# A change to a kernel

A Trainium2 kernel in raw Bass. Each change is traced through the code before it is run; then its result is given, and at the end why.

## The inputs

From the reference program:

~~~python
kernel_name = 'mk_flamingo_gated_d2_seqx_r4_67ae4e'
~~~

The reference program's inputs, by name, type and shape:

~~~text
x: float32 [16, 128, 256]
ctx_1024: float32 [16, 128, 256]
mask_BxS_ik0: int32 [16, 128]
g_xattn: float32 [2]
g_ffn: float32 [2]
L0_xattn_Wq: float32 [256, 256]
L0_xattn_bq: float32 [256]
L0_xattn_Wk: float32 [256, 256]
L0_xattn_bk: float32 [256]
L0_xattn_Wv: float32 [256, 256]
L0_xattn_bv: float32 [256]
L0_xattn_Wo: float32 [256, 256]
L0_xattn_bo: float32 [256]
L0_ffn_Wg: float32 [16, 256]
L0_ffn_W1: float32 [16, 256, 256]
L0_ffn_W2: float32 [16, 128, 256]
L0_ffn_Ws1: float32 [256, 512]
L0_ffn_Ws2: float32 [256, 256]
L1_xattn_Wq: float32 [256, 256]
L1_xattn_bq: float32 [256]
L1_xattn_Wk: float32 [256, 256]
L1_xattn_bk: float32 [256]
L1_xattn_Wv: float32 [256, 256]
L1_xattn_bv: float32 [256]
L1_xattn_Wo: float32 [256, 256]
L1_xattn_bo: float32 [256]
L1_ffn_router_w: float32 [256, 8]
L1_ffn_router_b: float32 [8]
L1_ffn_W1: float32 [8, 256, 1024]
L1_ffn_b1: float32 [8, 1024]
L1_ffn_W2: float32 [8, 1024, 256]
L1_ffn_b2: float32 [8, 256]
~~~

## The kernel

This version passes the check below. Parts that the changes do not touch are left out, as marked.

~~~python
from contextlib import ExitStack
import concourse.bass as bass
from concourse import mybir
F32 = mybir.dt.float32
BF16 = mybir.dt.bfloat16
I32 = mybir.dt.int32
U16 = mybir.dt.uint16
ALU = mybir.AluOpType
ACT = mybir.ActivationFunctionType
AX = mybir.AxisListType
P = 128
T = 16
D = 256
# ... lines 14 to 21 left out
WORK = 11760
# ... lines 23 to 34 left out
TAG = 4
SLAB = (KT * 2 * F0 + D, F1 + (F1 // P // 2) * D)
class Tile:
    def __init__(self, r, off, unroll=2):
        self.r, self.off, self.unroll = r, off, unroll
    def plus(self, k):
        return Tile(self.r, self.off + k, self.unroll)
    @property
    def v(self):
        return self.unroll * self.r + self.off
    @property
    def par(self):
        return self.off % 2
    @property
    def half(self):
        return self.unroll // 2 * self.r + self.off // 2
    @property
    def quarter(self):
        assert self.unroll == 4
        return self.r + self.off // 4
# ... lines 55 to 58 left out
def need(eng, sem, v):
    if isinstance(v, int) and v <= 0:
        return
    eng.wait_ge(sem, v)
# ... lines 63 to 68 left out
class Experts:
# ... lines 70 to 82 left out
    def last(self, scale, back=1):
        return self.bounded(self.eng.snap(self.kept[back - 1]), scale)
class Gate:
    def __init__(self, eng, passed):
        self.eng, self.passed, self.count, self.trips = eng, passed, 0, 1
    def __call__(self, *waits):
        for sem, v in waits:
            need(self.eng, sem, v)
# ... lines 91 to 94 left out
        if self.count:
            self.eng.wait_ge(self.passed, self.count)
# ... lines 97 to 123 stand in the diff
def tiles(eng, n, first, last, step, gate=None, unroll=2):
    trips = (n - first - last) // unroll
    assert first + unroll * trips + last == n
    for i in range(first):
        step(Tile(0, i, unroll))
    if gate:
        gate.trips = trips
    if trips:
        with eng.Fori(0, trips) as r:
            for i in range(unroll):
                step(Tile(r, first + i, unroll))
    if gate:
        gate.trips = 1
    for i in range(n - last, n):
        step(Tile(0, i, unroll))
def build(nc, A, out):
    with ExitStack() as ctx:
        def sb(name, shape, dt=F32):
            return ctx.enter_context(nc.sbuf_tensor(name, shape, dt))
        def sem(name):
            return ctx.enter_context(nc.semaphore(name))
        def sem2(name):
            return [sem(f"{name}{i}") for i in range(2)]
        bank = [ctx.enter_context(nc.psum_tensor(f"bank{i}", [P, 512], F32)) for i in range(8)]
# ... lines 148 to 191 left out
        work = sb("work", [P, WORK])
        used = [0]
        def part(cols):
            v = work[:, used[0]:used[0] + cols]
            used[0] += cols
# ... lines 197 to 200 left out
        shared_cols = used[0]
# ... lines 202 to 205 left out
        vpad = [part(H // 2 * VB) for _ in range(2)]
        oT = part(KT * P)
# ... lines 208 to 213 stand in the diff
        xs = [v.bitcast(BF16) for v in xs_tagged]
        tags = part(T * TAG).rearrange("p (t k) -> p t k", t=T)
# ... lines 216 to 221 stand in the diff
        rtmp = [part(48 * 16) for _ in range(4)]
        rsmall = part(16 * T)
        used[0] = shared_cols - SLAB[1]
# ... lines 225 to 228 left out
        assert used[0] <= shared_cols
        used[0] = 0
        rows_tagged = [part(2 * (D + TAG)) for _ in range(2)]
# ... lines 232 to 283 left out
        const_in = sem("const_in")
        cf_in, cb_in, stairs_in, gate_in, mask_in = sem("cf_in"), sem("cb_in"), sem("stairs_in"), sem("gate_in"), sem("mask_in")
        wat_in = {n: sem("wat_in_" + n) for n in "qkvo"}
        bv_in = sem("bv_in")
        ctx_in, x_in = sem2("ctx_in"), sem2("x_in")
        stage_in = sem2("stage_in")
        sw_in = sem("sw_in")
        zero_set, zero_out = sem("zero_set"), sem("zero_out")
        set_ok, half_set = sem("set_ok"), sem("half_set")
        ones_ok = sem("ones_ok")
        st_ok, mv_ok, ve_ok, rstd_ok, xn_ok, pe_T, xnT_ok = (
            sem2(s) for s in ("st_ok", "mv_ok", "ve_ok", "rstd_ok", "xn_ok", "pe_T", "xnT_ok"))
        pe_k, pe_v, pe_q = sem("pe_k"), sem("pe_v"), sem("pe_q")
        k_ok, v_ok, q_ok = sem("k_ok"), sem("v_ok"), sem("q_ok")
        bias_ok, row_ok, qrow_ok = sem("bias_ok"), sem("row_ok"), sem("qrow_ok")
        pe_s, mx_ok, mh_ok, ml_ok, pe_mt, mt_ok = (sem(s) for s in ("pe_s", "mx_ok", "mh_ok", "ml_ok", "pe_mt", "mt_ok"))
        pe_e, exp_ok, pe_pv = sem("pe_e"), sem("exp_ok"), sem("pe_pv")
        ln_ok, rs_ok, o_ok, pe_o, x_ok = (sem(s) for s in ("ln_ok", "rs_ok", "o_ok", "pe_o", "x_ok"))
        hi_ok, lo_ok = sem2("hi_ok"), sem2("lo_ok")
        ahead_in, ahead_hi, ahead_lo = sem("ahead_in"), sem("ahead_hi"), sem("ahead_lo")
        pe_lg, lg_ok, kept_ok, xr_ok, xshi_ok, xs_ok = (
            sem(s) for s in ("pe_lg", "lg_ok", "kept_ok", "xr_ok", "xshi_ok", "xs_ok"))
        dve_link = sem("dve_link")
        picked, both_ok, pe_rank, rank_read, pair_ok = (
            sem(s) for s in ("picked", "both_ok", "pe_rank", "rank_read", "pair_ok"))
        expo_ok, m_ok, slot_ok, tail_ok = (sem(s) for s in ("expo_ok", "m_ok", "slot_ok", "tail_ok"))
        tail_out = sem2("tail_out")
        xthi_ok, xt_ok, index_ok = sem("xthi_ok"), sem("xt_ok"), sem("index_ok")
        scattered = sem2("scattered")
        sh_up, sh_sig, sh_h, sh_hi, sh_lo, sh_dn, sh_x = (
            sem("sh_" + s) for s in ("up", "sig", "h", "hi", "lo", "dn", "x"))
        sws_ok = sem("sws_ok")
        ex = [{s: sem(f"ex{L}_{s}") for s in
               ("rows0", "rows1", "pe_rT", "rT", "up", "upb", "sig", "h", "ha", "hi", "lo", "dn", "y") + (() if L else ("out0", "out1"))}
              for L in range(2)]
        got = sem2("got")
        blank_ok, code_ok, less_ok, fade_ok, tag_ok = (sem(s) for s in ("blank_ok", "code_ok", "less_ok", "fade_ok", "tag_ok"))
        tags_read, same_ok, inverse_ok, weight_ok, scaled = (
            sem(s) for s in ("tags_read", "same_ok", "inverse_ok", "weight_ok", "scaled"))
        added = [sem(f"added{i}") for i in range(4)]
        half_ok, cx_ok = sem("half_ok"), sem("cx_ok")
        now_ok = sem("now_ok")
        b2_in = sem("b2_in")
        stored = sem2("stored")
        gate_sem = {e: sem("gate_" + e) for e in ("act", "dve", "pe", "pool", "sp")}
        def fill_tails(eng, L, first, n, done):
            regs = [eng.alloc_register(f"tail{L}_{first}_{i}") for i in range(4)]
            for e in range(first, first + n, 4):
                eng.reg_load(regs, tail[0:1, e:e + 4])
                for r in regs:
                    after = nc.s_assert_within(eng.snap(r), 0, EXPERTS[L] * REGION - P,
                                               skip_runtime_bounds_check_because="a region has P rows more than tokens")
                    eng.dma_start(xg[L][bass.ds(after, P), :], blank[:].bitcast(I32) if L else zeros).then_inc(done, 16)
        block = ctx.enter_context(nc.Block())
        @block.sync
        def _(sp):
# ... lines 340 to 384 left out
            for L in range(2):
# ... lines 386 to 390 left out
                def attend(t, L=L):
# ... lines 392 to 407 left out
                    sp.dma_start(xg[L][bass.ds(some * t.v + EXPERTS[L] * REGION, some), :],
                                 blank[some * t.par:some * t.par + some, :].bitcast(I32) if L else zeros[0:some, :]).then_inc(zero_out, 16)
# ... lines 410 to 419 left out
                s = ex[L]
                sp.wait_ge(tail_ok, L + 1)
                fill_tails(sp, L, 0, EXPERTS[L] // (1 + L), tail_out[0])
                for o in range(2):
                    sp.wait_ge(scattered[o], 32 * T // 2 * (L + 1))
                sp.wait_ge(tail_out[0], 16 * (EXPERTS[0] + L * EXPERTS[1] // 2))
                if L:
                    sp.wait_ge(tail_out[1], 16 * EXPERTS[1] // 2)
                sp.wait_ge(zero_out, 16 * T * (L + 1))
                sp.wait_ge(slot_ok, L + 1)
                def row_of(J, i, L=L):
                    r = sp.value_load(tile_row[0:1, bass.ds(2 * J.v + i, 1)])
                    return nc.s_assert_within(r, 0, EXPERTS[L] * REGION + (SPARE[L] - 1) * P,
                                              skip_runtime_bounds_check_because="the table is clamped when it is made")
                def load_rows(J, L=L, s=s, row_of=row_of):
# ... lines 435 to 440 left out
                    for i in range(2):
                        sp.dma_start((rows_in if L else rows0)[J.par][:, i, :], xg[L][bass.ds(row_of(J, i), P), :]).then_inc(s[f"rows{J.par}"], 16)
# ... lines 443 to 462 left out
        def _(pool):
            gate = Gate(pool, gate_sem["pool"])
# ... lines 465 to 467 left out
            pool.memset(blank[:, 2 * D:2 * D + 2 * TAG], 0.0).then_inc(half_set, 1)
            pool.wait_ge(half_set, 2)
            def power(w, n):
                need(pool, ve_ok[w], n.v + 1)
                to = column_of(kept_rstd, n) if w else rstd[w][:]
                pool.tensor_tensor(to, vareps[w][:], mhalf[:], ALU.pow).then_inc(rstd_ok[w], 1)
            def split_lo(L, step):
                for tile, half, n in staged(L, step):
                    c = slab_half(L, half)
                    pool.wait_ge(hi_ok[half], n + 1)
                    if L and tile == 7:
                        pool.wait_ge(q_ok, T + T // 2 * (half + 1))
                    pool.tensor_tensor(wlo[L][:, tile, c], stage[:, c], whi[L][:, tile, c], ALU.subtract).then_inc(lo_ok[half], 1)
            def split_ahead(step):
# ... lines 482 to 484 left out
                pool.tensor_tensor(wlo[1][:, tile, c], stage[:, slab_half(1, 1)], whi[1][:, tile, c], ALU.subtract).then_inc(ahead_lo, 1)
            def split_shared(half):
                c = slice(half * NS // 2, (half + 1) * NS // 2)
                pool.wait_ge(sws_ok, 1)
                pool.tensor_tensor(slo[:, c], sstage[:, c], shi[:, c], ALU.subtract).then_inc(sws_ok, 1)
            def fetch(t):
                gate((got[t.par], 32 * t.half), (cx_ok, t.v - 1))
# ... lines 492 to 494 left out
                gate((now_ok, t.v + 1))
                for c in range(2):
                    pool.indirect_dma_start(gathered[t.par][c], None, y,
                                            bass.IndirectOffsetOnAxis(ap=slot_now[:, t.par, c:c + 1], axis=0)).then_inc(got[t.par], 16)
# ... lines 499 to 505 stand in the diff
                pool.tensor_tensor(at(xT, t.v)[:, KT * P:], xnT[2 + t.par], at(xT, t.v)[:, 0:KT * P], ALU.subtract).then_inc(xt_ok, 1)
            def shared_low(t):
                pool.wait_ge(sh_hi, t.v + 1)
                pool.tensor_tensor(sh_hlo[t.par], sh_hid[t.par], sh_hhi[t.par], ALU.subtract).then_inc(sh_lo, 1)
            def scatter(L, t):
                n = t.plus(T * L)
                gate((xs_ok, n.v + 1), (pair_ok, n.half + 1))
                if L:
# ... lines 514 to 520 stand in the diff
                need(pool, s["y"], 2 * J.v + n)
                dst = y.rearrange("(j i p) d -> j p i d", i=2, p=P)[bass.ds(J.v, 1)].rearrange("a p i d -> (a p) i d")
# ... lines 523 to 529 left out
            for L in range(2):
# ... lines 531 to 538 left out
                power(0, Tile(0, T * L))
                if L:
# ... lines 541 to 547 stand in the diff
                            pool.wait_ge(pe_s, 4 * (T * L + t.v) + 1)
                        split_lo(L, t.v - 1)
                        if L == 0 and t.v - 1 in AHEAD:
                            split_ahead(t.v - 1)
# ... lines 552 to 592 stand in the diff
                if L == 0:
                    tiles(pool, SLOT_TILES[0] // 2, 2, 2, store_y)
# ... lines 595 to 598 left out
            gate.close()
        @block.scalar
        def _(act):
            gate = Gate(act, gate_sem["act"])
# ... lines 603 to 610 left out
            def values(L, t):
# ... lines 612 to 616 left out
                act.activation(vpad[t.par].rearrange("p (n c w) -> p n c w", c=3, w=HD)[:, :, 0:3:2, :],
                               bank[6][:, D:2 * D].rearrange("p (n c w) -> p n c w", c=2, w=HD), ACT.Copy).then_inc(v_ok, 1)
            def queries(t):
                need(act, pe_q, t.v + 1)
                need(act, pe_e, 4 * t.v - 4)
                act.activation(qT[t.par], bank[6][:, 0:D], ACT.Copy, scale=1.0 / 4).then_inc(q_ok, 1)
            def xnT_copy(w, L, t):
# ... lines 624 to 628 left out
                if w and L == 0:
                    need(act, xt_ok, t.v - 1)
                    gate((pe_T[1], t.v + 1))
                    act.activation(at(xT, t.v)[:, 0:KT * P], bank[5][:, D:2 * D], ACT.Copy).then_inc(xthi_ok, 1)
# ... lines 633 to 646 stand in the diff
                need(act, pe_e, 4 * n.v)
                act.activation(mT, bank[5][:, D:D + P // 2].bitcast(BF16), ACT.Copy).then_inc(mt_ok, 1)
# ... lines 649 to 670 left out
            def shared_high(t):
                need(act, sh_h, t.v + 1)
                need(act, sh_dn, t.v - 1)
                act.activation(sh_hhi[t.par], sh_hid[t.par], ACT.Copy).then_inc(sh_hi, 1)
# ... lines 675 to 679 left out
            def split_hi(L, tile, half, n):
# ... lines 681 to 685 left out
                act.activation(whi[L][:, tile, c], stage[:, c], ACT.Copy).then_inc(hi_ok[half], 1)
            def split_ahead(step):
                tile, half, k = AHEAD[step]
                act.wait_ge(ahead_in, 16 * (k + 1))
                act.activation(whi[1][:, tile, slab_half(1, half)], stage[:, slab_half(1, 1)], ACT.Copy).then_inc(ahead_hi, 1)
# ... lines 691 to 693 left out
            for L in range(2):
# ... lines 695 to 704 left out
                    queries(Tile(0, 0))
                def fade(k):
# ... lines 707 to 713 stand in the diff
                        xnT_copy(1, L, t.plus(-3))
                    if t.v == T + 1:
                        xnT_copy(1, L, t.plus(-2))
                    if inside(t, 1) and not (L and t.v == 0):
                        keys(L, t.plus(1))
                    if inside(t, 0) and not (L and t.v == 0):
# ... lines 720 to 732 stand in the diff
                            high_rows(L, k)
                    if inside(t, -1) and t.v < T:
                        inverse_sums(L, t.plus(-1))
                    if L == 0 and inside(t, 1):
                        queries(t.plus(1))
                    if inside(t, 0):
# ... lines 739 to 744 stand in the diff
                            if t.v == T - 1 and i == 0:
# ... lines 746 to 751 stand in the diff
                tiles(act, T + LAG, T + LAG, 0, attend, gate)
                if L:
                    act.wait_ge(tail_ok, 2)
                    fill_tails(act, 1, EXPERTS[1] // 2, EXPERTS[1] // 2, tail_out[1])
                if L == 0:
                    for i, pair in enumerate(LEFT):
                        shared(pair)
                        if i == 0:
                            high_rows(L, Tile(0, T - 1))
# ... lines 761 to 766 left out
                def turn(j, s=s, L=L):
                    need(act, s["pe_rT"], j.v + 1)
                    need(act, s["upb" if L else "up"], j.v - 3)
                    act.activation(rowsT[j.off % 4], bank[j.par][:, 0:2 * P].bitcast(BF16), ACT.Copy).then_inc(s["rT"], 1)
                def expert0(j, s=s):
# ... lines 772 to 781 left out
                    act.activation(hid0_hi[q], hid0[q], ACT.Copy).then_inc(s["hi"], 1)
                experts, number = Experts(nc, act, "act_expert", L), []
                def expert1(j, s=s, experts=experts, number=number):
# ... lines 785 to 799 left out
                    act.activation(hid_hi[j.off % 4], hid[j.par], ACT.Copy).then_inc(s["hi"], 1)
# ... lines 801 to 806 left out
        def _(dve):
            gate = Gate(dve, gate_sem["dve"])
# ... lines 809 to 813 left out
            def moments(w, L, t, *waits):
                n = t.plus(T * L)
                gate(*waits)
# ... lines 817 to 821 left out
            def normalise(w, L, t):
# ... lines 823 to 828 left out
                if w:
                    dve.tensor_scalar(column_of(kept_shift, t), meanvar[w][:, 0:1], over, -1.0, ALU.mult,
                                      ALU.mult).then_inc(kept_ok, 1)
            def scores(L, t):
# ... lines 833 to 838 left out
                to = mrow.rearrange("p (i c) -> p i c", i=4)
                need(dve, mx_ok, 4 * n.v + 4)
                need(dve, pe_mt, n.v)
                dve.tensor_scalar(to[:, :, 0:GH], rowmax, -1.0, None, ALU.mult).then_inc(mh_ok, 1)
                need(dve, mh_ok, n.v + 1)
                dve.scalar_tensor_tensor(out=to[:, :, GH:2 * GH], in0=rowmax, scalar=-1.0, in1=to[:, :, 0:GH], op0=ALU.mult,
                                         op1=ALU.subtract).then_inc(ml_ok, 1)
# ... lines 846 to 863 left out
            def bias_high(L, half):
# ... lines 865 to 871 left out
                dve.tensor_tensor(bias32[:, c], bias32[:, c], bias3[:, c], ALU.subtract).then_inc(dve_link, 1)
                links[0] += 1
            def bias_low(L, half):
# ... lines 875 to 878 left out
                link(dve.tensor_tensor(bias32[64:128, c], bias32[64:128, c], bias3[64:128, c], ALU.subtract))
                dve.tensor_copy(bias3[64:128, c], bias32[64:128, c]).then_inc(bias_ok, 1)
            def combine(t):
                need(dve, got[t.par], 32 * (t.half + 1))
                for c, done in enumerate((half_ok, cx_ok)):
                    dve.scalar_tensor_tensor(out=at(x, t.v), in0=gathered[t.par][c], scalar=gsel[:, c, bass.ds(t.v, 1)],
# ... lines 885 to 890 stand in the diff
                need(dve, pe_lg, n.v + 1)
# ... lines 892 to 897 left out
            def choose(L, t, part):
                n, E = t.plus(T * L), EXPERTS[L]
                pair, rest, tmp, ohs, prod, both, m, m3, r = chosen(L)
                oh, at4, rank = ohs[t.v // 2 % 2], t.v % 4, tmp
                if part < 2:
# ... lines 903 to 906 left out
                    if part:
# ... lines 908 to 911 left out
                        if L:
                            dve.tensor_scalar(tags[:, t.v:t.v + 2, 1], m[:, 0, :], -1.0, float(E), ALU.mult, ALU.add)
                            need(dve, fade_ok, t.half)
                            dve.tensor_tensor(less, top[:, :, 1], top[:, :, 0], ALU.subtract).then_inc(less_ok, 1)
                        else:
                            dve.tensor_scalar(best[:, :, t.v:t.v + 2], top[:, :, 0:2].rearrange("p t c -> p c t"), 1.0, None, ALU.mult)
                elif part == 2:
                    need(dve, pe_rank, n.half + 1)
                    link(dve.tensor_tensor(rank, bank[7][:, D + 32:D + 32 + 2 * E].rearrange("p (t e) -> p t e", t=2),
                                           taken[:, 0:E].unsqueeze(1).to_broadcast([P, 2, E]), ALU.add))
                    dve.tensor_tensor(taken[:, 0:E], taken[:, 0:E], bank[7][:, D + 96:D + 96 + E], ALU.add).then_inc(rank_read, 1)
                else:
                    link(dve.tensor_tensor(prod, oh, rank.unsqueeze(1).to_broadcast([P, 2, 2, E]), ALU.mult))
                    link(dve.tensor_reduce(m3, prod, AX.X, ALU.add))
                    for o in range(2):
                        need(dve, scattered[o], 32 * (n.half - 1))
                    dve.tensor_copy(slot_pair[:, :, at4:at4 + 2], m3).then_inc(pair_ok, 1)
                    if L == 0:
                        dve.tensor_scalar(row[:, :, t.v:t.v + 2], m3, 1.0, None, ALU.mult).then_inc(row_ok, 1)
            def shared_h(t):
# ... lines 932 to 934 left out
            def shared_low(t):
                need(dve, sh_hi, t.v + 1)
                dve.tensor_tensor(sh_hlo[t.par], sh_hid[t.par], sh_hhi[t.par], ALU.subtract).then_inc(sh_lo, 1)
# ... lines 938 to 951 left out
            for L in range(2):
# ... lines 953 to 995 left out
                def attend(t, L=L, loaded=loaded):
                    def last(k, *parts):
                        for part in parts:
                            choose(L, Tile(0, k), part)
# ... lines 1000 to 1013 left out
                    if L and inside(t, -1) and t.v < T - 1:
# ... lines 1015 to 1020 stand in the diff
                        moments(1, L, t.plus(-1), (x_ok, t.v + T * L))
                    if L == 0 and t.v == T:
# ... lines 1023 to 1043 stand in the diff
                        logits(L, t.plus(-2))
                    elif t.v == T + 1:
                        last(12, 2, 3)
# ... lines 1047 to 1049 left out
                        last(14, 0, 1)
                    elif t.v == T + 2:
# ... lines 1052 to 1057 stand in the diff
                dve.tensor_copy(tail[:, 0:E], taken[:, 0:E]).then_inc(tail_ok, 1)
                small = [rsmall[:, i * T:(i + 1) * T] for i in range(16)]
                count, whole = small[8][:, 0:E], small[9].bitcast(I32)[:, 0:E]
                link(dve.tensor_tensor(count, taken[:, 0:E], region[:, 0:E], ALU.subtract))
# ... lines 1062 to 1066 left out
                step, a = 1, 0
                while step < E:
                    dve.tensor_copy(ends[1 - a][:, 0:step], ends[a][:, 0:step])
                    link(dve.tensor_tensor(ends[1 - a][:, step:E], ends[a][:, step:E], ends[a][:, 0:E - step], ALU.add))
                    step, a = 2 * step, 1 - a
# ... lines 1072 to 1080 left out
                dve.tensor_scalar(tile_expert[:, 0:nj], te_f, float(E - 1), None, ALU.min)
# ... lines 1082 to 1091 stand in the diff
                    dve.tensor_scalar(tile_code[:], te_f, -1.0, float(E), ALU.mult, ALU.add).then_inc(code_ok, 1)
                def weights_begin(L=L, E=E, small=small):
                    dve.tensor_tensor(small[1], best[:, 1, :], best[:, 0, :], ALU.subtract).then_inc(m_ok, 1)
                    if L == 0:
                        dve.tensor_tensor(rtmp[0][:, 0:T * E].rearrange("p (t e) -> p t e", t=T),
                                          logit.rearrange("p (t e) -> p t e", t=T),
                                          best[:, 0, :].unsqueeze(2).to_broadcast([P, T, E]), ALU.subtract).then_inc(m_ok, 1)
# ... lines 1099 to 1113 left out
                def slots_end(L=L, skip=before_row(3)):
                    link(dve.tensor_reduce(rtmp[0][:, 640:640 + 2 * T], skip, AX.X, ALU.add))
                    dve.tensor_tensor(slot[:].rearrange("p c t -> p (c t)"), row[:].rearrange("p c t -> p (c t)"), rtmp[0][:, 640:640 + 2 * T],
                                      ALU.subtract).then_inc(index_ok, 1)
# ... lines 1118 to 1129 left out
                def result(j, L=L, s=s, number=number):
                    need(dve, s["dn"], j.v + 1)
                    J = j.off % 4 // 2
                    if L == 0:
                        need(dve, s[f"out{J}"], 16 * j.quarter)
                    to = yrow[J][:, j.par, :]
                    if L and isinstance(j.v, int) and j.v == 0:
                        dve.wait_ge(b2_in, 16)
                    if L == 0:
                        dve.tensor_copy(to, bank[6 + j.par][:, 0:D]).then_inc(s["y"], 1)
                    else:
# ... lines 1141 to 1144 left out
                        dve.tensor_scalar(to, yraw[j.par], weight[:, bass.ds(j.v, 1)], tgate[:, 3:4], ALU.mult, ALU.mult).then_inc(scaled, 1)
                def weigh(j, s=s):
                    which, code, fade = (row_tags[j.off // 2 % 2][:, :, k] for k in range(3))
# ... lines 1148 to 1152 left out
                    dve.tensor_scalar(inv, fade, 1.0, None, ALU.add).then_inc(inverse_ok, 1)
                    need(dve, same_ok, j.half + 1)
                    dve.tensor_tensor(weight[:, c], same, fade, ALU.max).then_inc(tags_read, 1)
# ... lines 1156 to 1160 left out
                def expert0(j, s=s, result=result):
# ... lines 1162 to 1171 left out
                    dve.tensor_tensor(hid0_lo[q], hid0[q], hid0_hi[q], ALU.subtract).then_inc(s["lo"], 1)
                def expert1(j, s=s, result=result, experts=experts, number=number):
                    more = not isinstance(j.v, int)
# ... lines 1175 to 1193 left out
                    dve.tensor_tensor(hid_lo[j.off % 4], hid[j.par], hid_hi[j.off % 4], ALU.subtract).then_inc(s["lo"], 1)
# ... lines 1195 to 1208 left out
        def _(pe):
            gate = Gate(pe, gate_sem["pe"])
# ... lines 1211 to 1215 left out
            def proj_k(L, t):
# ... lines 1217 to 1219 left out
                for m in range(KT):
                    to = bank[6][:, m * P:(m + 1) * P]
# ... lines 1222 to 1225 left out
            def proj_v(L, t):
# ... lines 1227 to 1231 left out
                to = bank[6][:, D:2 * D]
# ... lines 1233 to 1235 left out
            def proj_q(L, t):
# ... lines 1237 to 1241 left out
                for m in range(KT):
                    to = bank[6][:, m * P:(m + 1) * P]
# ... lines 1244 to 1312 left out
            def bank7_read(L, residuals, routed, ranked):
                need(pe, x_ok, T * L + residuals)
                need(pe, lg_ok, T * L + routed)
                need(pe, rank_read, T // 2 * L + ranked)
# ... lines 1317 to 1322 left out
            def rank(L, t):
                n, E = t.plus(T * L), EXPERTS[L]
                both = chosen(L)[5]
                need(pe, both_ok, n.half + 1)
                ranks, totals = bank[7][:, D + 32:D + 32 + 2 * E], bank[7][:, D + 96:D + 96 + E]
                pe.matmul(ranks, earlier, both, start=True, stop=False, skip_group_check=True)
                pe.matmul(ranks[:, E:2 * E], onesb, both[:, 0:E], start=False, stop=True, skip_group_check=True)
                pe.matmul(totals, onesb, both[:, 0:E], start=True, stop=False, skip_group_check=True)
                i = pe.matmul(totals, onesb, both[:, E:2 * E], start=False, stop=True, skip_group_check=True)
                i.then_inc(pe_rank, 1)
# ... lines 1333 to 1339 left out
            def idle(n):
                with pe.Fori(0, n):
                    for _ in range(2):
                        pe.matmul(bank[7][:], zeros[:, 0:P], zeros, start=True, stop=True)
# ... lines 1344 to 1374 left out
            for L in range(2):
# ... lines 1376 to 1409 left out
                def attend(t, L=L, late=late):
# ... lines 1411 to 1425 left out
                    if L == 0 and v == T:
# ... lines 1427 to 1433 stand in the diff
                        need(pe, mt_ok, t.plus(T * L).v + 1)
# ... lines 1435 to 1440 left out
                    if v == T - 1:
# ... lines 1442 to 1450 stand in the diff
                    if inside(t, -2) and v < T - 1:
                        need(pe, mt_ok, t.plus(T * L).v + 1)
                        turn_x(1, L, t.plus(-2))
                    if v == T:
# ... lines 1455 to 1457 left out
                        bank7_read(L, T, 14, 6)
                        route(L, t.plus(-2))
                    elif v == T + 1:
                        bank7_read(L, T, 15, 6)
                        rank(L, Tile(0, 12))
# ... lines 1463 to 1468 left out
                    elif v == T + 2:
                        if L == 0:
                            shared(Tile(0, 6))
                        bank7_read(L, T, 16, 7)
                        rank(L, Tile(0, 14))
# ... lines 1474 to 1482 left out
                    pe.wait_ge(sh_x, T)
# ... lines 1484 to 1490 stand in the diff
                    need(pe, s["rT"], j.v - 1)
                    to = bank[j.par][:, 0:2 * P].bitcast(BF16)
                    for c in range(4):
                        i = pe.transpose(to[:, c * P:(c + 1) * P], rows[J][:, j.par, c * P:(c + 1) * P], identb)
# ... lines 1495 to 1499 left out
                def up(e, j, L, m, k, to):
# ... lines 1501 to 1529 left out
                def begin(j, L=L, s=s, turn_rows=turn_rows, experts=experts, number=number, slabs=slabs):
                    more = not isinstance(j.v, int)
# ... lines 1532 to 1555 left out
                def expert0(j, s=s, begin=begin, end=end, up=up, down=down, hidden_ready=hidden_ready, number=number):
                    before = not isinstance(j.v, int) or j.v > 1
# ... lines 1558 to 1570 left out
                def expert1(j, s=s, begin=begin, end=end, up=up, down=down, hidden_ready=hidden_ready, number=number):
                    before = not isinstance(j.v, int) or j.v > 1
# ... lines 1573 to 1611 left out
    for L in range(2):
# ... lines 1613 to 1616 left out
    for L in range(2):
# ... lines 1618 to 1653 left out
~~~

## The check

Each version is built for the chip and then run in the instruction-level simulator with its race detector on. The run must end, and the outputs must be finite and agree with the reference within bounds. A version can fail by a data race, a semaphore race, a deadlock, NaN or inf, wrong values, a read of memory that it has not written, or a refusal by the build. The simulator fills memory that was never written with NaN and refuses most reads of bytes that still belong to an earlier tile.

## Change 1, to the kernel above

~~~diff
--- before.py
+++ after.py
@@ -97,27 +97,33 @@
 def slab_half(L, half):
     return slice(half * SLAB[L] // 2, (half + 1) * SLAB[L] // 2)
 AHEAD = {step: (10 + k // 2, k % 2, k) for k, step in enumerate((0, 1, 2, 3, 4, 8, 9, 10, 11, 12, 13, 14))}
-ALONE = {9: (9, 0, T + 8), 11: (9, 1, T + 8), 13: (7, 0, T + 9), 15: (7, 1, T + 9)}
+ALONE = {6: (6, 0, T + 6), 7: (6, 1, T + 6), 8: (8, 0, T + 7), 9: (8, 1, T + 7), 10: (9, 0, T + 8), 11: (9, 1, T + 8),
+         12: (7, 0, T + 9), 15: (7, 1, T + 9)}
 def staged(L, step):
     if L == 0:
         return [(step, half, step) for half in range(2)]
-    if step < 8:
-        return [(step + step // 7, half, T + step) for half in range(2)]
+    if step < 6:
+        return [(step, half, T + step) for half in range(2)]
     return [ALONE[step]] if step in ALONE else []
 def inside(t, k):
     return not isinstance(t.v, int) or 0 <= t.v + k < T
 def step_is(t, *steps):
     return isinstance(t.v, int) and t.v in steps
-LATE = 14
 ROWS_LAST = {16: (9, 10), 17: (11, 12), 18: (13, 14, 15)}
-def rows_at(t):
+def rows_at(L, t):
+    if L:
+        return [t.plus(-6)] if inside(t, -6) and t.v < T else []
     if t.v in ROWS_LAST:
         return [Tile(0, k) for k in ROWS_LAST[t.v]]
     return [t.plus(-7)] if inside(t, -7) else []
-def rows_sent(t):
+def rows_sent(L, t):
+    if L:
+        return [t.plus(-7)] if inside(t, -7) and t.v < T else []
     if t.v in ROWS_LAST:
-        return ([Tile(0, 8)] if t.v == T else []) + rows_at(t)
+        return ([Tile(0, 8)] if t.v == T else []) + rows_at(L, t)
     return [t.plus(-8)] if inside(t, -8) else []
+def row_buffer(L, t):
+    return 2 + t.par if L and t.v in (10, 11, 14, 15) else t.par
 def pair_of(q):
     return [Tile(0, q), Tile(0, q + 1)]
 LEFT = [[Tile(0, q), Tile(0, q + 1)] for q in range(8, T, 2)]
@@ -208,6 +214,7 @@
         rsum = part(D)
         rowmax = bank[0][:, 0:H].rearrange("p (i c) -> p i c", i=4)
         mT, mrow = (part(P // 2).bitcast(BF16) for _ in range(2))
+        more = [used[0]]
         ygot = [part(D) for _ in range(2)]
         xr = part(D)
         xs_tagged = [part(D + TAG) for _ in range(2)]
@@ -216,6 +223,9 @@
         less = part(2)
         stairs = part(STAIR).bitcast(BF16)
         used[0] -= STAIR
+        more.append(used[0])
+        xs_tagged += [work[:, o:o + D + TAG] for o in more]
+        xs += [v.bitcast(BF16) for v in xs_tagged[2:]]
         gathered = [ygot, [part(D) for _ in range(2)]]
         assert used[0] <= WORK
         used[0] = shared_cols
@@ -499,7 +509,7 @@
             def low_rows(L, t):
                 n = t.plus(T * L)
                 gate((xshi_ok, n.v + 1))
-                pool.tensor_tensor(xs[t.par][:, D:2 * D], xr, xs[t.par][:, 0:D], ALU.subtract).then_inc(xs_ok, 1)
+                pool.tensor_tensor(xs[row_buffer(L, t)][:, D:2 * D], xr, xs[row_buffer(L, t)][:, 0:D], ALU.subtract).then_inc(xs_ok, 1)
             def low_turned(t):
                 need(pool, xnT_ok[1], t.v + 1)
                 gate((xthi_ok, t.v + 1))
@@ -514,7 +524,7 @@
                     pool.wait_ge(tag_ok, t.v + 1)
                 for c in range(2):
                     pool.indirect_dma_start(xg[L], bass.IndirectOffsetOnAxis(ap=slot_pair[:, c, t.v % 4:t.v % 4 + 1], axis=0),
-                                            xs_tagged[t.par].bitcast(I32) if L else xs[t.par][:, 0:2 * D], None).then_inc(scattered[t.par], 16)
+                                            xs_tagged[row_buffer(L, t)].bitcast(I32) if L else xs[t.par][:, 0:2 * D], None).then_inc(scattered[t.par], 16)
             def store_y(J):
                 s = ex[0]
                 n = min(2, RUN_TILES[0] - 2 * J.v) if isinstance(J.v, int) else 2
@@ -541,7 +551,7 @@
                     fetch(Tile(0, 2))
                 power(0, Tile(0, T * L + 1))
                 def attend(t, L=L):
-                    made, sent = rows_at(t), rows_sent(t)
+                    made, sent = rows_at(L, t), rows_sent(L, t)
                     jobs = staged(L, t.v - 1) if 1 <= t.v < T else []
                     if inside(t, -1) and t.v < T:
                         if jobs or L == 0:
@@ -552,41 +562,52 @@
                         if L == 0 and t.v in (6, 7):
                             split_shared(t.v - 6)
                         pool.wait_ge(pe_pv, T * L + t.v)
+                    early = L and inside(t, 3) and not sent and len(jobs) != 1
                     if L and t.v < T:
                         for k in sent:
                             scatter(L, k)
-                    if L and inside(t, 3) and len(jobs) != 1:
+                    if early:
                         fetch(t.plus(3))
                     if inside(t, 2):
                         power(0, t.plus(T * L + 2))
                     if inside(t, -2) and t.v < T:
                         power(1, t.plus(T * L - 2))
+                    if L and t.v == T:
+                        scatter(L, Tile(0, 10))
                     if t.v == T:
                         power(1, t.plus(T * L - 1))
+                    if L and t.v >= T:
+                        for k in {T: (11,), T + 1: (12, 13), T + 2: (14, 15)}[t.v]:
+                            scatter(L, Tile(0, k))
+                        if t.v == T + 2:
+                            split_lo(L, T - 1)
                     if L == 0 and t.v < T:
                         for k in sent:
                             scatter(L, k)
-                    if L and inside(t, 3) and len(jobs) == 1:
+                    if L and inside(t, 3) and not early:
                         fetch(t.plus(3))
                     if t.v < T:
                         for k in made:
                             low_rows(L, k)
                     if t.v == T - 1:
                         power(1, t.plus(T * L - 1))
-                        split_lo(L, t.v)
-                    if t.v == T:
+                        if L:
+                            scatter(L, Tile(0, 9))
+                        else:
+                            split_lo(L, t.v)
+                    if L == 0 and t.v == T:
                         scatter(L, sent[0])
                         low_rows(L, made[0])
                     if L == 0:
                         for k in {T: (13, 14), T + 1: (15,)}.get(t.v, (t.v - 3,)):
                             if 0 <= k < T:
                                 low_turned(Tile(0, k))
-                    if t.v >= T:
+                    if L == 0 and t.v >= T:
                         for i, k in enumerate(made):
-                            if (i or t.v > T) and not (L and k.v >= LATE):
+                            if i or t.v > T:
                                 low_rows(L, k)
                             scatter(L, k)
-                            if L == 0 and t.v == T + 2:
+                            if t.v == T + 2:
                                 for q in LEFT[i] + (LEFT[i + 1] if i == 2 else []):
                                     shared_low(q)
                 tiles(pool, T + LAG, T + LAG, 0, attend, gate)
@@ -633,14 +654,17 @@
                 act.activation(xnT[2 * w + t.par], bank[5][:, w * D:(w + 1) * D], ACT.Copy).then_inc(xnT_ok[w], 1)
             def high_rows(L, t):
                 n = t.plus(T * L)
-                gate((kept_ok, n.v + 1), (xs_ok, n.v), (scattered[t.par], 32 * n.half))
+                before = n.half if L == 0 or t.v < 10 else T // 2 + (t.v - 4) // 2 + 1 if t.v >= 12 else T // 2
+                gate((kept_ok, n.v + 1), (xs_ok, n.v), (scattered[t.par], 32 * before))
+                if L and t.v in (10, 11):
+                    act.wait_ge(cx_ok, T)
                 act.activation(xr, at(x, t.v), ACT.Identity, scale=kept_rstd[:, bass.ds(t.v, 1)],
                                bias=kept_shift[:, bass.ds(t.v, 1)]).then_inc(xr_ok, 1)
                 need(act, xr_ok, n.v + 1)
-                act.activation(xs[t.par][:, 0:D], xr, ACT.Copy).then_inc(xshi_ok, 1)
-                if L:
-                    act.wait_ge(fade_ok, t.half + 1)
-                    act.activation(xs_tagged[t.par][:, D:D + TAG], tags[:, t.v, :], ACT.Copy).then_inc(tag_ok, 1)
+                act.activation(xs[row_buffer(L, t)][:, 0:D], xr, ACT.Copy).then_inc(xshi_ok, 1)
+            def row_tags_in(t):
+                act.wait_ge(fade_ok, t.half + 1)
+                act.activation(xs_tagged[row_buffer(1, t)][:, D:D + TAG], tags[:, t.v, :], ACT.Copy).then_inc(tag_ok, 1)
             def max_copy(L, t):
                 n = t.plus(T * L)
                 need(act, pe_mt, n.v + 1)
@@ -707,7 +731,7 @@
                     need(act, less_ok, k // 2 + 1)
                     act.activation(tags[:, k:k + 2, 2], less, ACT.Exp).then_inc(fade_ok, 1)
                 def attend(t, L=L):
-                    rows = rows_at(t)
+                    rows = rows_at(L, t)
                     if inside(t, 1):
                         xnT_copy(0, L, t.plus(1))
                     if inside(t, -3) and t.v < T + 1:
@@ -720,13 +744,28 @@
                         values(L, t)
                     if L == 0 and t.v == T:
                         shared(pair_of(0))
+                    if L and t.v == T:
+                        high_rows(L, Tile(0, 11))
+                        row_tags_in(Tile(0, 11))
                     if t.v == T:
                         xnT_copy(1, L, t.plus(-2))
-                    if L and t.v >= 7 and (t.v % 2 or t.v >= T):
-                        fade({T: 10, T + 1: 12, T + 2: 14}.get(t.v, t.v - 7))
-                    last = 0 if t.v < T else len(rows) if L else 1
-                    for k in rows[:last]:
-                        high_rows(L, k)
+                    if L and 6 <= t.v < T and t.v % 2 == 0:
+                        fade(t.v - 6)
+                    if L and t.v == T:
+                        high_rows(L, Tile(0, 12))
+                    if L and t.v == T + 1:
+                        fade(12)
+                        row_tags_in(Tile(0, 12))
+                        high_rows(L, Tile(0, 13))
+                        row_tags_in(Tile(0, 13))
+                        high_rows(L, Tile(0, 14))
+                    if L and t.v == T + 2:
+                        fade(14)
+                        row_tags_in(Tile(0, 14))
+                        high_rows(L, Tile(0, 15))
+                        row_tags_in(Tile(0, 15))
+                    if L == 0 and t.v >= T:
+                        high_rows(L, rows[0])
                     if L == 0 and t.v >= T:
                         shared(pair_of(2 * (t.v - T) + 2))
                         for k in rows[1:2]:
@@ -739,6 +778,8 @@
                         max_copy(L, t)
                         for k in rows:
                             high_rows(L, k)
+                            if L:
+                                row_tags_in(k)
                         exps(L, t)
                         for i, job in enumerate(staged(L, t.v)):
                             split_hi(L, *job)
@@ -746,6 +787,10 @@
                                 inverse_sums(L, t)
                         if L == 0 and t.v in AHEAD:
                             split_ahead(t.v)
+                    if L and t.v == T - 1:
+                        fade(10)
+                        high_rows(L, Tile(0, 10))
+                        row_tags_in(Tile(0, 10))
                     if L == 0 and isinstance(t.v, int) and t.v == 5:
                         act.wait_ge(sw_in, 16)
                         act.activation(shi, sstage, ACT.Copy).then_inc(sws_ok, 1)
@@ -885,6 +930,10 @@
                                              in1=at(x, t.v), op0=ALU.mult, op1=ALU.add).then_inc(done, 1)
                     if c == 0:
                         need(dve, half_ok, t.v + 1)
+            def rows_low(t):
+                dve.wait_ge(xshi_ok, T + t.v + 1)
+                to = xs[row_buffer(1, t)]
+                dve.tensor_tensor(to[:, D:2 * D], xr, to[:, 0:D], ALU.subtract).then_inc(xs_ok, 1)
             def logits(L, t):
                 n, E = t.plus(T * L), EXPERTS[L]
                 pair = chosen(L)[0][:, t.par, :]
@@ -1015,6 +1064,8 @@
                         residual(L, t.plus(-1))
                     if inside(t, -2) and t.v < T:
                         normalise(1, L, t.plus(-2))
+                    if L and t.v == T:
+                        rows_low(Tile(0, 11))
                     if inside(t, -1) and (t.v >= T - 1 or L == 0):
                         residual(L, t.plus(-1))
                     if step_is(t, T - 1, T):
@@ -1023,21 +1074,29 @@
                         shared(pair_of(0))
                     if t.v < T:
                         if t.v % 2 and t.v >= 5:
-                            last(t.v - 5, 0)
-                        if t.v % 2 == 0 and t.v >= 6:
+                            last(t.v - 5, *range(1 + L))
+                        if L == 0 and t.v % 2 == 0 and t.v >= 6:
                             last(t.v - 6, 1)
+                    if L and t.v == T:
+                        rows_low(Tile(0, 12))
                     if step_is(t, T - 1, T):
                         normalise(1, L, t.plus(-1))
                     if t.v == T - 1:
                         divide(L, t)
+                        if L:
+                            rows_low(Tile(0, 10))
                     if t.v <= T and inside(t, -3):
                         logits(L, t.plus(-3))
-                    if t.v < T and t.v % 2 and t.v >= 7:
-                        last(t.v - 7, 2, 3)
+                    if t.v < T and t.v % 2 == 1 - L and t.v >= 7 - L:
+                        last(t.v - 7 + L, 2, 3)
                     if t.v == T - 1:
-                        last(10, 1)
+                        if L:
+                            last(10, 2, 3)
+                        else:
+                            last(10, 1)
                     elif t.v == T:
-                        last(10, 2, 3)
+                        if L == 0:
+                            last(10, 2, 3)
                         last(12, 0, 1)
                         if L == 0:
                             shared(pair_of(2))
@@ -1052,6 +1111,8 @@
                         last(14, 2, 3)
                         if L == 0:
                             shared(pair_of(6))
+                    if L and t.v >= T:
+                        rows_low(Tile(0, t.v - 3))
                 tiles(dve, T + LAG, T + LAG, 0, attend, gate)
                 E, nj = EXPERTS[L], SLOT_TILES[L]
                 dve.wait_ge(rank_read, T // 2 * (L + 1))
@@ -1082,10 +1143,6 @@
                 link(dve.tensor_tensor(row_f, row_f, starts[:, 0:nj], ALU.add))
                 dve.tensor_scalar(tile_row[:, 0:nj], row_f, float(E * REGION + (SPARE[L] - 1) * P), None,
                                   ALU.min).then_inc(slot_ok, 1)
-                if L:
-                    for k in range(LATE, T):
-                        dve.wait_ge(xshi_ok, T + k + 1)
-                        dve.tensor_tensor(xs[k % 2][:, D:2 * D], xr, xs[k % 2][:, 0:D], ALU.subtract).then_inc(xs_ok, 1)
                 def before_row(i, E=E):
                     return rtmp[i][:, 0:2 * T * (E - 1)].rearrange("p (j e) -> p j e", e=E - 1)
                 if L:
@@ -1427,7 +1484,7 @@
                         for q in pair_of(0):
                             shared(q)
                     if inside(t, -1):
-                        bank7_read(L, v - 1, max(0, v - 3), max(0, (v - 6) // 2))
+                        bank7_read(L, v - 1, max(0, v - 3), 6 if L and v == T else max(0, (v - 6 + L) // 2))
                         proj_o(L, t.plus(-1))
                     if inside(t, 2):
                         proj_k(L, t.plus(2))
@@ -1442,9 +1499,9 @@
                         weigh_v(L, t)
                     if inside(t, -1):
                         need(pe, x_ok, v + T * L)
-                    if v % 2 and 7 <= v < T:
-                        rank(L, t.plus(-7))
-                    if v == T:
+                    if v % 2 == 1 - L and 7 - L <= v < T:
+                        rank(L, t.plus(-7 + L))
+                    if v == T - L:
                         rank(L, Tile(0, 10))
                     if v <= T and inside(t, -3):
                         route(L, t.plus(-3))
@@ -1484,7 +1541,7 @@
                 s = ex[L]
                 pe.wait_ge(slot_ok, L + 1)
                 if L:
-                    idle(20)
+                    idle(14)
                 def turn_rows(j, s=s, rows=rows1 if L else rows0):
                     J = j.off % 4 // 2
                     need(pe, s[f"rows{J}"], 32 * (j.quarter + 1))
~~~

### Trace

1. The hunks in order:
 - `staged`/`ALONE`: layer-1 steps 6..15 each stage one half. `rows_at`/`rows_sent` take L, and `row_buffer` sends rows 10, 11, 14, 15 to buffers 2 and 3.
 - Memory: `xs_tagged` gains two views in `work`, at `more[0]` (start of `ygot`) and `more[1]` (start of `gathered[1]`).
 - Pool: `low_rows` and `scatter` use `row_buffer`. Layer-1 scatters 9..15 move to T-1, T, T, T+1, T+1, T+2, T+2, and `split_lo(L, T - 1)` moves to T+2.
 - Act: `high_rows` has a new `before`, a `cx_ok` wait, and the tags split into `row_tags_in`. `fade` and the late rows move.
 - DVE: `rows_low` takes rows 10..15, the `LATE` block is removed, and `choose` parts move one step earlier.
 - PE: `rank` moves one step earlier, and `idle(14)` replaces `idle(20)`.

2. Staging. Half 0 of layer 1 runs tile 6 (T+6), 8 (T+7), 9 (T+8), 7 (T+9) at steps 6, 8, 10, 12. Half 1 runs the same at 7, 9, 11, 15. Tiles 10..15 come from `AHEAD`. Each half counts upward without a gap, so `hi_ok[half]` at `n + 1` stays in order. The step-15 job is done by pool at T+2 after `scatter(15)`, and no printed layer-1 wait in the loop needs it sooner. The SP stage loads are left out.

3. New buffers. Each is D + TAG = 260 columns. Buffer 2 covers `ygot[0]` and 4 columns of `ygot[1]`. Buffer 3 covers `gathered[1][0]` and 4 columns of its neighbour. Do the gathers or `combine` still touch them? Row 10 runs `act.wait_ge(cx_ok, T)` before its first write. `cx_ok` counts the second accumulation of each `combine`, which itself waited on `got`. Sixteen of them end every read, and each gather ended before its read. No space is added, since the views alias allocated columns.

4. Which rows are made and sent? Pool's `low_rows` covers 0..9 (t = 6..15). DVE covers 10 (T-1), 11, 12, 13 (T), 14 (T+1), 15 (T+2). Sends are 0..8, then 9, 10, 11, 12, 13, 14, 15. Every row appears once, and `xs_ok` is serial because `high_rows` waits on `xs_ok` at `n.v`.

5. Deadlock?
 - Act at T-1: `fade(10)` needs `less_ok` 6, which DVE gives at t=15 by `last(10, 0, 1)`. `high_rows(10)` needs `xs_ok` 26, from pool's `low_rows(9)` at the same step.
 - DVE's `rows_low(10)` then `last(10, 2, 3)` need PE's `rank(10)` at v = T-1, whose `both_ok` comes from the earlier choose.
 - At T, DVE's `rows_low(13)` waits for act's T+1, whose `fade(12)` needs `less_ok` 7, given earlier at T by `last(12, 0, 1)`.
 - `rows_low(14)` at T+1 needs `scattered[0]` 448, which pool's `scatter(10)` at T supplies.
 - Row 15 needs `less_ok` 8 from T+1. No cycle appears in the printed lines.

6. PE's `bank7_read` count. In layer 1, `rank` runs at even v from 6. At v=15, (15-6+1)//2 = 5 ranks read, pairs 0..8, which is right. At T it is 6, pair 10 having been read at DVE's T-1. The banks are unchanged.

7. Buffer reuse values.
 - Row 12: 8 + (12-4)//2 + 1 = 13, so `scattered[0] >= 416`. That is eight layer-0 rows plus rows 0, 2, 4, 6, 8. Buffer 0 was last used by row 8, so the count is the right number.
 - Row 13 gives 13 through row 9, and row 14 gives 14 through row 10.
 - Row 15 also gives 14, through row 11.

8. Can another increment meet the 416? Row 10 has even parity too, and its scatter runs `.then_inc(scattered[t.par], 16)` twice on `scattered[0]`. Row 10's own `high_rows` waits only `before = T // 2`, that is `scattered[0] >= 256`, met since layer 0. In the version before, row 10 waited `32 * n.half` = 32*13 = 416, so row 8 had landed before row 10 could be issued. That wait is gone.

9. Is row 8's completion ordered before row 10's issue by something else? Pool issues `scatter(8)` at t=15, `scatter(9)` at its end, and `scatter(10)` at T. The conditions of `scatter(10)` are:
 - `xs_ok` 27, from `rows_low(10)`.
 - `tag_ok` 11, from act's T-1.
 - `pair_ok` 14, from `choose(10, 3)`, with n = 26 and half 13. Its `need(dve, scattered[o], 32 * (n.half - 1))` is 384, which is rows through 6.

 None of these needs row 8 done. Act's wait for 416 belongs to row 12, which comes after row 10's T-1 work. `scatter(9)` waits on `scattered` nowhere in its printed lines. So rows 8 and 10, four DMAs, can be in flight on `scattered[0]` together.

10. Does the common pool queue order them? The Trainium skill's page on DMA says that nothing orders DMAs across the 16 engines and that placement on one queue is no substitute for the completion semaphore. It also warns that two in-flight DMAs sharing a semaphore let a wait pass on the later one's increments. Here `scattered[0]` stands at 384 and 32 more may come partly from row 10, while row 8's DMA still reads buffer 0. Act's `high_rows(12)` would then overwrite it.

11. The pattern repeats. `scattered[1] >= 416` for row 13 can be met by row 11, whose own wait is also 256. DVE's `choose(12, 3)` at T+1 waits 416 on both semaphores with rows 10 and 11 possibly in flight. Rows 14 and 15, and `choose(14, 3)`, wait 448 while rows 12 and 13 may be in flight.

12. Weighing. Coverage, counts, aliasing and the waiting chain hold up. The fault is that a wait on `scattered[0]` or `scattered[1]` can be met by increments of different scatters, because the two extra buffers dropped the wait that kept one row per parity in flight. The overwrite of buffer 0 is its consequence, but the ambiguous wait is met first. The forecast is a semaphore race at `high_rows(12)` or the neighbouring `choose`. A pass remains possible only if the checker takes one queue's DMAs as finishing in order.

Verdict before the run: it fails with a semaphore race (chance of passing: 24 in 100).

### Result

The version failed with a semaphore race.

~~~text
SemaphoreRace: Activation (I-3588) waits for semaphore $188 scattered0 >= 416, which can be met by Pool (I-1655) (incremented it to 400), Pool (I-1658) (incremented it to 416) and also by Pool (I-1679) (incremented it to 432), Pool (I-1682) (incremented it to 448): on hardware the wait may pass after either.
~~~

## Trying a fix

Steps 8 to 11 found this fault: Activation's 416 in `high_rows(12)` counts row 8, likely Pool I-1655 and I-1658, yet row 10, likely I-1679 and I-1682, can supply it. Waiting in `scatter` restores one row in flight per parity and also covers row 11 and the `choose` waits.

~~~diff
--- before.py
+++ after.py
@@ -523,4 +523,6 @@
                 if L:
                     pool.wait_ge(tag_ok, t.v + 1)
+                    if t.v >= 10:
+                        pool.wait_ge(scattered[t.par], 32 * n.half)
                 for c in range(2):
                     pool.indirect_dma_start(xg[L], bass.IndirectOffsetOnAxis(ap=slot_pair[:, c, t.v % 4:t.v % 4 + 1], axis=0),
~~~

Pool now waits for 416 before rows 10 and 11, 448 before 12 and 13, and 480 before 14 and 15. Each later increment is thus ordered after those that `high_rows` and `choose` count. The new waits need only DMAs issued earlier, so no deadlock arises, and buffers 2 and 3 stay in use. The remaining risk is a hidden fault, such as those buffers overlapping `rtmp`, whose offsets rest on left-out lines. A pass is more likely than not. Chance of passing: 80 in 100.

The patched version failed with a data race.

~~~text
RaceCondition: Single-core race (core 0)
WRITE(work) without proper synchronization with prior op READ(work) which is Pool instruction #326, but this WRITE is only synchronized with Pool instructions through #315.
Prior Instruction I-1738 :  PL TensorTensor wait:S[q_ok]>=32 out=[dt.bfloat16@arena_set+31744:[[65536, 128], [1, 1024]]] in=[dt.float32@work_set+3072:[[11760, 128], [1, 1024]], dt.bfloat16@arena_set+29696:[[65536, 128], [1, 1024]]] op=AluOpType.subtract  update:S[lo_ok1]++1
Current Instruction I-3706 : ACT Activation out=[dt.float32@work_set+2960:[[11760, 128], [1, 128]]] in=[dt.float32@bank3_set+384:[[512, 128], [1, 128]], dt.float32@b1_set:R[Activation_tmp_3704][[64, 128], [1, 1]], 1, 0] func=ActivationFunctionType.Relu  update:S[ex1_ha]++1
~~~

### A second try, on top of the first

The semaphore race is gone, and a data race that it hid now shows. Pool I-1738, #326, waits `q_ok` 32, so it is the step-15 `split_lo` of tile 7, half 1, which reads `work` columns 3072 to 4095. Activation I-3706 writes columns 2960 to 3087 there and updates `ex1_ha`, but knows Pool only through #315. The change set this off by moving `split_lo(L, T - 1)` from T-1 to after `scatter(15)` at T+2: what follows that scatter no longer follows the split. A repair must order the expert phase after it. Half 1 gets T + 10 increments of `lo_ok[1]`, steps 0 to 15 of layer 0 and T to T+9 of layer 1. Activation waits for them directly; SP waits before loading rows, which covers later writers on other engines.

~~~diff
--- before.py
+++ after.py
@@ -436,4 +436,5 @@
                 if L:
                     sp.wait_ge(tail_out[1], 16 * EXPERTS[1] // 2)
+                    sp.wait_ge(lo_ok[1], T + 10)
                 sp.wait_ge(zero_out, 16 * T * (L + 1))
                 sp.wait_ge(slot_ok, L + 1)
@@ -801,4 +802,5 @@
                     act.wait_ge(tail_ok, 2)
                     fill_tails(act, 1, EXPERTS[1] // 2, EXPERTS[1] // 2, tail_out[1])
+                    act.wait_ge(lo_ok[1], T + 10)
                 if L == 0:
                     for i, pair in enumerate(LEFT):
~~~

The count 26 is the last that `lo_ok[1]` reaches, so no uncounted increment can meet it, and I-3706 then follows I-1738. Pool's split needs `hi_ok[1]`, `q_ok` and `scatter(15)`, all supplied before the new waits, so no cycle arises. A further late reader or writer of `work`, such as rows 14 and 15 in buffers 2 and 3 against left-out expert tiles, may still show. A pass is likelier than not. Chance of passing: 77 in 100.

The patched version passed the check.

The run confirms that both faults are cured (simulator only; the patched version was not run on a chip). The spare buffers stay, but row 10 is no longer issued while row 8's scatter is in flight, and likewise for later pairs. The 480 before rows 14 and 15 guards no printed wait. The Activation and SP waits were not tested apart; that SP's covers later writers is a guess at left-out lines.

## Why change 1 failed

For a wait for at least a count of DMA increments, an increment that it did not count must be ordered after the wait or after the increments that it counted. In the original kernel row 10 waited `32 * n.half` = 416 in `high_rows`, which gave the second order. The message reports a wait with neither order, and the Trainium skill's DMA page warns of the same case: with two DMAs in flight on one semaphore, a wait can pass on the later one's engine increments.

A chip could be harmed: `high_rows(12)` may overwrite buffer 0 while row 8 is still being read (not run).

The second fault has its own rule: a write must be ordered after every earlier read of its bytes, and a wait on an engine's earlier instruction says nothing of its later ones. With `split_lo` at T-1, a wait for Pool's last scatters likely also covered it; the lines that would show this are partly left out.

The trace in hindsight. The first forecast was right about the semaphore race. Steps 8 and 9 decided it: row 10 waits only 256, and nothing else in its conditions waits for row 8. Step 1 is false in "layer-1 steps 6..15 each stage one half": `ALONE` has keys 6 to 12 and 15, so steps 13 and 14 stage nothing; step 2 lists them rightly. Step 12's doubt, that queue mates might be taken as finishing in order, is settled by the message. Step 11's further waits (rows 13, 14, 15 and `choose`) were not reported on their own; the patched version passed with their counts unchanged, because Pool's waits now order the later increments after the counted ones. Step 5 is loose in one place: `rows_low(10)` waits only for `xshi_ok`, and it is `last(10, 2, 3)` that needs `rank(10)`. Step 2 asked only whether a wait inside the loop needs the late `split_lo` sooner, and the trace did not follow its read of `work` past the loop. The data race lay there, so step 12's "Coverage, counts, aliasing and the waiting chain hold up" went too far.

To carry over. When extra buffers let a DMA drop its wait on the previous user, check whether both DMAs still increment one semaphore: a wait that counts only the earlier one can then be met by the later one, unless the later increments are ordered after that wait or after the increments that it counts. Where neither holds, give each buffer its own semaphore and recount every waiter, or make the issuing engine wait for one of the two first. When an instruction moves behind the last one that others wait for, find who reuses its bytes, and where nothing else orders them after it, add a wait that does.
